# A change to a kernel

A Trainium2 kernel in raw Bass. Each change is traced through the code before it is run; then its result is given, and at the end why.

## The inputs

From the reference program:

~~~python
kernel_name = 'mk_flamingo_gated_d1_seqx_r4_3f2243'
~~~

The reference program's inputs, by name, type and shape:

~~~text
x: float32 [8, 112, 512]
ctx_2048: float32 [8, 375, 512]
g_xattn: float32 [1]
g_ffn: float32 [1]
L0_xattn_ln_w: float32 [512]
L0_xattn_ln_b: float32 [512]
L0_xattn_wq: float32 [2048, 512]
L0_xattn_wq_scale: float32 []
L0_xattn_q_in_scale: float32 [512]
L0_xattn_wqx: float32 [2048, 512]
L0_xattn_wqx_scale: float32 []
L0_xattn_qx_in_scale: float32 [512]
L0_xattn_wk: float32 [1024, 512]
L0_xattn_wk_scale: float32 []
L0_xattn_k_in_scale: float32 [512]
L0_xattn_wv: float32 [1024, 512]
L0_xattn_wv_scale: float32 []
L0_xattn_v_in_scale: float32 [512]
L0_xattn_w_kv_x: float32 [2048, 512]
L0_xattn_qln_w: float32 [128]
L0_xattn_qln_b: float32 [128]
L0_xattn_kln_w: float32 [128]
L0_xattn_kln_b: float32 [128]
L0_xattn_qxln_w: float32 [128]
L0_xattn_qxln_b: float32 [128]
L0_xattn_kxln_w: float32 [128]
L0_xattn_kxln_b: float32 [128]
L0_xattn_wproj: float32 [512, 4096]
L0_xattn_proj_w_scale: float32 []
L0_xattn_proj_in_scale: float32 []
L0_xattn_proj_smooth: float32 [4096]
L0_ffn_Wr: float32 [512, 8]
L0_ffn_Wg: float32 [8, 512, 512]
L0_ffn_Wu: float32 [8, 512, 512]
L0_ffn_Wd: float32 [8, 512, 512]
~~~

## The kernel

This version passes the check below. Parts that the changes do not touch are left out, as marked.

~~~python
from contextlib import ExitStack
import concourse.bass as bass
from concourse import mybir
F32 = mybir.dt.float32
F32R = mybir.dt.float32r
BF16 = mybir.dt.bfloat16
U16 = mybir.dt.uint16
U32 = mybir.dt.uint32
ALU = mybir.AluOpType
ACT = mybir.ActivationFunctionType
AX = mybir.AxisListType.X
P = 128
B, T, D = 8, 112, 512
TC, NC = 375, 3
CT = TC // NC
KB = D // P
NH, G, HD = 16, 8, 128
HPG = NH // G
GP = 4
HP = NH // GP
NT = B * T
EX, FF = 8, 512
FB = FF // P
HALF = NT // 2
EPS = 1e-5
SCALE = float(HD) ** -0.5
FP8_MAX = 448.0
CQ, CQX, CK, CKX, CVX, CV = 0, 512, 1024, 1280, 1536, 1792
WC = 2048
LNC = 1536
V_LNW, V_LNB, V_SQ, V_SQX, V_SK, V_SV = 0, 4, 8, 12, 16, 20
V_QW, V_QB, V_KW, V_KB, V_QXW, V_QXB, V_KXW, V_KXB = range(24, 32)
NV = 32
S_WQ, S_WQX, S_WK, S_WV, S_PIN, S_PW, S_GX, S_GF = range(8)
def transformer_block(nc, x, ctxT, vecs, scalars, smooth, w_in, wproj, Wr, Wg, Wu, Wd, out):
    catd = nc.dram_tensor("cat_scratch", (GP * B, P, 8 * T), BF16)
    cat_w = catd.ap() if hasattr(catd, "ap") else catd
    with ExitStack() as top:
        def sb(ctx, name, shape, dt=F32):
            return ctx.enter_context(nc.sbuf_tensor(name, shape, dt))
        def ps(ctx, name, shape, dt=F32):
            return ctx.enter_context(nc.psum_tensor(name, shape, dt))
        def sem(ctx, name):
            return ctx.enter_context(nc.semaphore(name))
# ... lines 45 to 53 left out
            smi = sb(c, "smi", [P, GP, 8])
            wsc = sb(c, "wsc", [P, 4, KB])
            wmul = sb(c, "wmul", [P, KB, LNC // HD])
# ... lines 57 to 72 left out
def quantise_inputs(nc, c, sb, ps, sem, x, vecs, scalars, smooth, vec, scal, gate, proj_scale,
# ... lines 74 to 102 left out
    def _(sp):
        sp.dma_start(vec[:, :], vecs).then_inc(vec_in, 16)
        sp.dma_start(scal[:, :], scalars.partition_broadcast(P)).then_inc(vec_in, 16)
        sp.dma_start(smr[:, :, :], smooth).then_inc(vec_in, 16)
        for b in range(B):
            sp.dma_start(xs[0:T, b, :], x[b]).then_inc(x_in[b], 16)
    @block.gpsimd
    def _(pool):
        pool.memset(ident[:, :], 0.0).then_inc(pool_self, 1)
        pool.memset(mhalf[:, :], -0.5).then_inc(pool_self, 1)
        pool.memset(epst[:, :], EPS).then_inc(pool_self, 1)
        pool.wait_ge(pool_self, 3)
        pool.affine_select(out=ident[:, :], in_=ident[:, :], compare_op=ALU.not_equal, fill=1.0,
                           base=0, pattern=[[-1, P]], channel_multiplier=1).then_inc(const_done, 1)
        for n, m in enumerate((mv, mv2)):
            pool.wait_ge(stat_done, n + 1)
            pool.tensor_tensor(rstd[0:T, n, :], m[0:T, :, 1], mhalf[0:T, 0:B],
                               ALU.pow).then_inc(rstd_done, 1)
    @block.scalar
    def _(act):
        act.wait_ge(vec_in, 48)
        act.activation(gate[:, :], scal[:, S_GX:S_GF + 1], ACT.Tanh).then_inc(scal_done, 1)
        for n in range(2 * KB):
            k, h = n // 2, n % 2
            act.wait_ge(tr_done, n + 1)
            act.activation(hT[:, k, h * HALF:(h + 1) * HALF], pt[:, n % 2, 0:HALF], ACT.Identity,
                           bias=vec[:, V_LNB + k:V_LNB + k + 1],
                           scale=vec[:, V_LNW + k:V_LNW + k + 1]).then_inc(hT_done, 1)
        act.wait_ge(hT_done, 2 * KB)
        act.wait_ge(inv_done, 1)
        for n in range(4):
            if n >= 2:
                act.wait_ge(round_done, n - 1)
            for k in range(KB):
                last = act.activation(yq[:, n % 2, k, :], hT[:, k, :], ACT.Copy, scale=inv[:, n, k:k + 1])
            last.then_inc(y_done, 1)
    @block.tensor
    def _(pe):
        pe.wait_ge(const_done, 1)
        pe.wait_ge(norm_done, 1)
        for n in range(2 * KB):
            k, h = n // 2, n % 2
            if n >= 2:
                pe.wait_ge(hT_done, n - 1)
            for b in range(4):
                t = pe.transpose(pt[:, n % 2, b * T:(b + 1) * T], xs[0:T, 4 * h + b, k * P:(k + 1) * P],
                                 ident[0:T, 0:T])
            t.then_inc(tr_done, 1)
    @block.vector
    def _(v):
        count = [0]
        def link(ins):
            count[0] += 1
            ins.then_inc(dve, 1)
            v.wait_ge(dve, count[0])
# ... lines 158 to 163 left out
        link(last)
        v.tensor_scalar(mv[0:T, :, 1], mv[0:T, :, 1], EPS, None, ALU.add).then_inc(stat_done, 1)
        v.wait_ge(vec_in, 48)
        v.reciprocal(inv[:, :, :].rearrange("p a b -> p (a b)"), vec[:, V_SQ:V_SV + KB]).then_inc(inv_done, 1)
# ... lines 168 to 171 left out
        link(last)
        for n, (lo, hi) in enumerate(((0, 4), (4, 8), (8, 10))):
            last = v.tensor_scalar(wmul[:, :, lo:hi], wsc[:, n, :].unsqueeze(2).to_broadcast([P, KB, hi - lo]),
                                   1.0 / HD, None, ALU.mult)
        v.memset(wmul[:, :, 10:12], 1.0 / HD)
        for col in (V_KW, V_KB, V_KXW, V_KXB):
            last = v.tensor_scalar(vec[:, col:col + 1], vec[:, col:col + 1], SCALE, None, ALU.mult)
        link(last)
# ... lines 180 to 192 left out
        link(last)
        v.tensor_scalar(mv2[0:T, :, 1], mv2[0:T, :, 1], EPS, None, ALU.add).then_inc(stat_done, 1)
        v.wait_ge(rstd_done, 2)
        for b in range(B):
# ... lines 197 to 203 left out
def flat(ap):
    return ap.rearrange("p a b -> p (a b)")
# ... lines 206 to 211 left out
def attention(nc, c, sb, ps, sem, ctxT, w_in, catd, vec, ident, mhalf, epst, xq, smi, wsc, wmul):
    w_raw = sb(c, "w_raw", [P, KB, WC])
    w_hi = sb(c, "w_hi", [P, KB, WC], F32R)
    w_lo = sb(c, "w_lo", [P, KB, WC], F32R)
    w_mean = sb(c, "w_mean", [P, KB, LNC // HD])
    smg = sb(c, "smg", [P, 8])
# ... lines 218 to 251 left out
    w_in_done = sem(c, "w_in_done")
    w_seen = sem(c, "w_seen")
    c_in_done = [sem(c, f"c_in{k}") for k in range(NC)]
    w_cen = sem(c, "w_cen")
    wh_done = sem(c, "wh_done")
    wl_done = [sem(c, f"wl_done{k}") for k in range(KB)]
    ch_done = sem(c, "ch_done")
    cl_done = sem(c, "cl_done")
    xqs_done = sem(c, "xqs_done")
    pj_rdy = sem(c, "pj_rdy")
# ... lines 262 to 278 left out
    ya_done = sem(c, "ya_done")
    ct_done = sem(c, "ct_done")
    cat_out = sem(c, "cat_out")
    dv = sem(c, "dve_chain1")
    chp = sem(c, "dve_chain_w")
    block = c.enter_context(nc.Block())
    def passes(eng, prepare, step):
        with eng.Fori(0, GP) as gp:
            prepare(gp)
            s0 = gp * B
            step(gp, s0, 0, None)
            with eng.Fori(0, 3) as i:
                s = s0 + 2 * i
                step(gp, s + 1, 1, s)
                step(gp, s + 2, 0, s + 1)
            step(gp, s0 + 7, 1, s0 + 6)
            step(gp, None, 0, s0 + 7)
    @block.sync
    def _(sp):
        def load_w(gp, first=False):
            for k in range(KB):
                if not first:
                    sp.wait_ge(wl_done[k], gp + 1)
                    sp.wait_ge(wh_done, 4 * gp + k + 1)
                sp.dma_start(w_raw[:, k, :], w_in[gp, :, k, :]).then_inc(w_in_done, 16)
        def load_c(s, b, k):
            sp.wait_ge(ch_done, 3 * s + k + 1)
            sp.wait_ge(cl_done, 3 * s + k + 1)
            sp.dma_start(c_raw[:, k, :, :], ctxT[b, k]).then_inc(c_in_done[k], 16)
        def store(st):
            sp.wait_ge(ct_done, st + 1)
            sp.dma_start(catd[st], cat[:, :]).then_inc(cat_out, 16)
        load_w(0, first=True)
        for gp in range(GP):
            s0 = gp * B
            for b in range(2):
                for k in range(NC):
                    load_c(s0 + b, b, k)
                if gp > 0:
                    store(s0 + b - 2)
            if gp + 1 < GP:
                load_w(gp + 1)
            else:
                sp.sem_inc(w_in_done, 16 * KB)
            with sp.Fori(2, B) as b:
                for k in range(NC):
                    load_c(s0 + b, b, k)
                store(s0 + b - 2)
        store(GP * B - 2)
        store(GP * B - 1)
        sp.wait_ge(cat_out, 16 * GP * B)
    @block.gpsimd
    def _(pool):
        pool.sem_inc(cl_done, 3)
        pool.sem_inc(wl_done[KB - 1], 1)
        pool.sem_inc(va_done, 6)
        pool.sem_inc(rs_done, 6)
        def rstd(s, j):
            rows, lo, hi = STAT[j]
            pool.wait_ge(rd_done, 6 * (s + 1) + j + 1)
            pool.tensor_tensor(va[0:rows, lo:hi], ss[0:rows, lo:hi], epst[0:rows, lo:hi],
                               ALU.add).then_inc(va_done, 1)
            pool.wait_ge(va_done, 6 * (s + 1) + j + 1)
            pool.wait_ge(ln_done, 6 * s + j + 1)
            pool.tensor_tensor(rs[0:rows, lo:hi], va[0:rows, lo:hi], mhalf[0:rows, lo:hi],
                               ALU.pow).then_inc(rs_done, 1)
        def c_low(s, k):
            pool.wait_ge(ch_done, 3 * (s + 1) + k + 1)
            pool.wait_ge(pj_rdy, 6 * s + 4 + k)
            pool.tensor_tensor(flat(c_lo[:, k, :, :]), flat(c_raw[:, k, :, :]),
                               flat(c_hi[:, k, :, :]).bitcast(F32), ALU.subtract).then_inc(cl_done, 1)
        def prepare(gp):
            k = KB - 1
            pool.wait_ge(wh_done, 4 * (gp + 1) + k + 1)
            pool.tensor_tensor(w_lo[:, k, :], w_raw[:, k, :], w_hi[:, k, :].bitcast(F32),
                               ALU.subtract).then_inc(wl_done[k], 1)
        def step(gp, s, par, t):
            if s is None:
                return
            for j in range(3):
                c_low(s, j)
                rstd(s, j)
            for j in range(3, 6):
                rstd(s, j)
        passes(pool, prepare, step)
    @block.scalar
    def _(act):
        act.sem_inc(ch_done, 3)
        act.sem_inc(pj_done, 6)
        act.sem_inc(t_done, 5)
        act.sem_inc(es_done, 1)
        act.sem_inc(ex_done, 4)
        act.sem_inc(wh_done, 4)
        def prepare(gp):
            act.wait_ge(pj_rdy, 6 * B * gp + 6)
            for k in range(KB):
                act.wait_ge(w_cen, 4 * gp + k + 1)
                act.activation(w_hi[:, k, :], w_raw[:, k, :], ACT.Copy).then_inc(wh_done, 1)
        def c_high(s, k):
            act.wait_ge(c_in_done[k], 16 * (s + 1))
            act.wait_ge(pj_rdy, 6 * s + 4 + k)
            act.activation(flat(c_hi[:, k, :, :]), flat(c_raw[:, k, :, :]), ACT.Copy).then_inc(ch_done, 1)
        def take(s, j, par):
            bank = p_proj[:, j % 2, :]
            act.wait_ge(pj_rdy, 6 * (s + 1) + j + 1)
            act.wait_ge(tr_rdy, 10 * s + (j + 1 if j < 3 else 5))
            if j < 2:
                act.activation((nq, nqx)[j][0:T, :], bank[0:T, :], ACT.Copy)
                n, rows = 512, T
            elif j == 2:
                act.wait_ge(ou_rdy, 2 * s)
                act.activation(nk[0:T, :], bank[0:T, 0:256], ACT.Copy)
                act.activation(val[0:T, par, :], bank[0:T, 256:512], ACT.Copy)
                n, rows = 256, T
            else:
                act.activation(nkx[0:CT, j - 3, :], bank[0:CT, 0:256], ACT.Copy)
                act.activation(valx[0:CT, par, j - 3, :], bank[0:CT, 256:512], ACT.Copy)
                n, rows = 256, CT
            act.wait_ge(rd_done, 6 * (s + 1) + j - 1)
            act.activation(sq[0:rows, j % 2, 0:n], bank[0:rows, 0:n], ACT.Square,
                           scale=float(HD) ** -0.5).then_inc(pj_done, 1)
        def turned(t, n):
            act.wait_ge(tr_rdy, 10 * (t + 1) + n + 1)
            if n in (0, 2):
                act.wait_ge(ss_rdy, t + 1)
            else:
                act.wait_ge(sx_rdy, 4 * t + 4)
            dst = (qT[:, :], qxT[:, :], kT[:, :], kxT[:, 0, :], kxT[:, 1, :])[n]
            w, b = ((V_QW, V_QB), (V_QXW, V_QXB), (V_KW, V_KB), (V_KXW, V_KXB), (V_KXW, V_KXB))[n]
            act.activation(dst, p_tr[:, n % 2, 0:TURNED[n]], ACT.Identity, bias=vec[:, b:b + 1],
                           scale=vec[:, w:w + 1]).then_inc(t_done, 1)
        def exp_self(t):
            act.wait_ge(ms_done, t + 2)
# ... lines 412 to 417 left out
        def exp_cross(t, h):
            act.wait_ge(mx_done, 4 * (t + 1) + h + 1)
            act.wait_ge(tr_rdy, 10 * t + 7 + h)
            act.wait_ge(nx_done, 4 * t + h + 1)
            act.activation(pcross[0:T, h, :], p_cross[0:T, h % 2, 0:TC], ACT.Exp,
                           bias=nmax[0:T, 4 + h:5 + h], accum_out=lsum[0:T, 4 + h:5 + h]).then_inc(ex_done, 1)
        def step(gp, s, par, t):
            A, Q = s is not None, t is not None
            if Q: turned(t, 0)
            if Q: turned(t, 1)
            if A: take(s, 0, par)
            if A: c_high(s, 0)
            if Q: turned(t, 2)
            if Q: turned(t, 3)
            if A: take(s, 1, par)
            if Q: exp_self(t)
            if Q: turned(t, 4)
            if A: c_high(s, 1)
            if Q: exp_cross(t, 0)
            if Q: exp_cross(t, 1)
            if A: take(s, 2, par)
            if A: c_high(s, 2)
            if Q: exp_cross(t, 2)
            if Q: exp_cross(t, 3)
            if A: take(s, 3, par)
            if A: take(s, 4, par)
            if A: take(s, 5, par)
        passes(act, prepare, step)
    @block.tensor
    def _(pe):
        pe.sem_inc(pj_rdy, 6)
        pe.sem_inc(tr_rdy, 10)
        pe.sem_inc(ss_rdy, 1)
        pe.sem_inc(sx_rdy, 4)
        pe.sem_inc(ou_rdy, 2)
        def project(s, j, gp=None):
            pe.wait_ge(pj_done, 6 * (s + 1) + j - 1)
            bank = p_proj[:, j % 2, :]
            if j == 0:
                pe.wait_ge(xqs_done, s + 1)
            if j < 3:
                for n, o, lo, w in (((0, 0, CQ, 512),), ((1, 0, CQX, 512),),
                                    ((2, 0, CK, 256), (3, 256, CV, 256)))[j]:
                    for i in range(2 * KB):
                        k = i // 2
                        if gp is not None and i % 2 == 0:
                            pe.wait_ge(wh_done, 4 * (gp + 1) + k + 1)
                            pe.wait_ge(wl_done[k], gp + 2)
                        m = pe.matmul(bank[0:T, o:o + w], xqs[:, n, k, :], (w_hi, w_lo)[i % 2][:, k, lo:lo + w],
                                      start=(i == 0), stop=(i == 2 * KB - 1))
            else:
                ch = j - 3
                pe.wait_ge(ch_done, 3 * (s + 1) + ch + 1)
                pe.wait_ge(cl_done, 3 * (s + 1) + ch + 1)
                for i in range(3 * KB):
                    k = i // 3
                    a, w = ((c_hi, w_hi), (c_hi, w_lo), (c_lo, w_hi))[i % 3]
                    m = pe.matmul(bank[0:CT, :], a[:, ch, k, :], w[:, k, CKX:CV],
                                  start=(i == 0), stop=(i == 3 * KB - 1))
            m.then_inc(pj_rdy, 1)
        def bank_free(t, n):
            if n < 2:
# ... lines 480 to 484 left out
        def turn(t, n):
            pe.wait_ge(ln_done, 6 * (t + 1) + (1, 2, 3, 6, 6)[n])
            bank_free(t, n)
            if n < 3:
                src = (nq, nqx, nk)[n]
                for h in range((4, 4, 2)[n]):
                    m = pe.transpose(p_tr[:, n % 2, h * T:(h + 1) * T], src[0:T, h * P:(h + 1) * P],
                                     ident[0:T, 0:T])
            else:
                for k in range(NC):
                    m = pe.transpose(p_tr[:, n % 2, k * CT:(k + 1) * CT],
                                     nkx[0:CT, k, (n - 3) * P:(n - 2) * P], ident[0:CT, 0:CT])
            m.then_inc(tr_rdy, 1)
# ... lines 498 to 504 left out
        def score_cross(t, h):
            pe.wait_ge(t_done, 5 * (t + 1) + 4 + h // HPG)
            pe.wait_ge(ex_done, 4 * (t + 1) + h - 1)
            pe.matmul(p_cross[0:T, h % 2, 0:TC], qxT[:, h * T:(h + 1) * T], kxT[:, h // HPG, :],
                      start=True, stop=True).then_inc(sx_rdy, 1)
        def turn_self(t):
            pe.wait_ge(ns_done, t + 2)
# ... lines 512 to 515 left out
        def turn_cross(t, h):
            pe.wait_ge(nx_done, 4 * (t + 1) + h + 1)
            bank_free(t, 6 + h)
            for k in range(NC):
                m = pe.transpose(p_tr[0:CT, h % 2, k * T:(k + 1) * T], pcross[0:T, h, k * CT:(k + 1) * CT],
                                 ident[0:T, 0:T])
            m.then_inc(tr_rdy, 1)
        def outputs(t, g, par):
            pe.wait_ge(pt_done, 5 * (t + 1) + (3, 5)[g])
            pe.wait_ge(pj_done, 6 * (t + 1) + 6)
            pe.wait_ge(ya_done, 2 * (t + 1) + g)
            pe.matmul(p_out[:, 0:HPG * T], val[0:T, par, g * P:(g + 1) * P],
                      flat(pselfT[0:T, HPG * g:HPG * (g + 1), :]), start=True, stop=True)
            for k in range(NC):
                m = pe.matmul(p_out[:, HPG * T:2 * HPG * T], valx[0:CT, par, k, g * P:(g + 1) * P],
                              flat(pcrossT[0:CT, k, HPG * g:HPG * (g + 1), :]),
                              start=(k == 0), stop=(k == NC - 1))
            m.then_inc(ou_rdy, 1)
        def step(gp, s, par, t):
            A, Q = s is not None, t is not None
            if A: project(s, 0, None if Q else gp)
            if Q: turn(t, 0)
            if Q: turn(t, 1)
            if A: project(s, 1)
            if Q: turn(t, 2)
            if Q: turn(t, 3)
            if A: project(s, 2)
            if Q: score_self(t)
            if Q: score_cross(t, 0)
            if Q: score_cross(t, 1)
            if Q: turn(t, 4)
            if A: project(s, 3)
            if Q: turn_self(t)
            if Q: turn_cross(t, 0)
            if Q: score_cross(t, 2)
            if Q: turn_cross(t, 1)
            if Q: score_cross(t, 3)
            if A: project(s, 4)
            if Q: outputs(t, 0, 1 - par)
            if Q: turn_cross(t, 2)
            if Q: turn_cross(t, 3)
            if A: project(s, 5)
            if Q: outputs(t, 1, 1 - par)
        passes(pe, lambda gp: None, step)
    @block.vector
    def _(v):
        v.sem_inc(rd_done, 6)
# ... lines 563 to 568 left out
        v.sem_inc(ya_done, 2)
        for k in range(KB - 1):
            v.sem_inc(wl_done[k], 1)
        CH, CHP = 9, 8
        SEG = ((CQ, CQX, 0, 4), (CQX, CK, 4, 8), (CK, CKX, 8, 10))
        def centre(g, k):
            raw = w_raw[:, k, :]
            heads = raw[:, 0:LNC].rearrange("p (h d) -> p h d", d=HD)
            v.tensor_reduce(w_mean[:, k, :], heads, AX, ALU.add).then_inc(chp, 1)
            v.wait_ge(chp, CHP * g + 2 * k + 1)
            v.tensor_tensor(w_mean[:, k, :], w_mean[:, k, :], wmul[:, k, :], ALU.mult).then_inc(chp, 1)
            v.wait_ge(chp, CHP * g + 2 * k + 2)
            for n, (lo, hi, h0, h1) in enumerate(SEG):
                mean = w_mean[:, k, h0:h1].unsqueeze(2).to_broadcast([P, h1 - h0, HD])
                v.scalar_tensor_tensor(out=heads[:, h0:h1, :], in0=heads[:, h0:h1, :],
                                       scalar=wsc[:, n, k:k + 1], in1=mean, op0=ALU.mult, op1=ALU.subtract)
            v.tensor_tensor(heads[:, 10:12, :], heads[:, 10:12, :],
                            w_mean[:, k, 10:12].unsqueeze(2).to_broadcast([P, 2, HD]), ALU.subtract)
            v.tensor_scalar(raw[:, CV:WC], raw[:, CV:WC], wsc[:, 3, k:k + 1], None,
                            ALU.mult).then_inc(w_cen, 1)
        def loaded(g):
            v.wait_ge(w_in_done, 16 * KB * (g + 1))
            v.sem_inc(w_seen, 1)
        def prepare(gp):
            v.wait_ge(ya_done, 2 * B * gp + 2)
            v.tensor_copy(smg[:, :], smi[:, gp, :])
            for k in range(KB - 1):
                v.wait_ge(wh_done, 4 * (gp + 1) + k + 1)
                v.wait_ge(pj_rdy, 6 * B * gp + 6)
                v.tensor_tensor(w_lo[:, k, :], w_raw[:, k, :], w_hi[:, k, :].bitcast(F32),
                                ALU.subtract).then_inc(wl_done[k], 1)
        def inputs(s, b):
            v.wait_ge(pj_rdy, 6 * s + 3)
            for n in range(4):
                last = v.tensor_copy(xqs[:, n, :, :], xq[:, n, :, bass.ds(b * T, T)])
            last.then_inc(xqs_done, 1)
        def sums(s, j):
            rows, lo, hi = STAT[j]
            v.wait_ge(pj_done, 6 * (s + 1) + j + 1)
            v.wait_ge(va_done, 6 * s + j + 1)
            v.tensor_reduce(ss[0:rows, lo:hi],
                            sq[0:rows, j % 2, 0:(hi - lo) * HD].rearrange("p (h d) -> p h d", d=HD),
                            AX, ALU.add).then_inc(rd_done, 1)
        def scale(s, j):
            rows, lo, hi = STAT[j]
            v.wait_ge(rs_done, 6 * (s + 1) + j + 1)
            buf = (nq[0:T, :], nqx[0:T, :], nk[0:T, :], nkx[0:CT, 0, :], nkx[0:CT, 1, :], nkx[0:CT, 2, :])[j]
            buf = buf.rearrange("p (h d) -> p h d", d=HD)
            v.tensor_tensor(buf, buf, rs[0:rows, lo:hi].unsqueeze(2).to_broadcast([rows, hi - lo, HD]),
                            ALU.mult).then_inc(ln_done, 1)
        def max_self(t):
            v.wait_ge(ss_rdy, t + 2)
            v.wait_ge(es_done, t + 1)
            v.tensor_reduce(nmax[0:T, 0:HP], p_self[0:T, 0:HP * T].rearrange("p (h d) -> p h d", d=T),
                            AX, ALU.max, negate=True).then_inc(ms_done, 1)
        def norm_self(t):
            v.wait_ge(es_done, t + 2)
            v.wait_ge(tr_rdy, 10 * t + 6)
            v.reciprocal(linv[0:T, 0:HP], lsum[0:T, 0:HP]).then_inc(dv, 1)
            v.wait_ge(dv, CH * t + 1)
            v.tensor_tensor(pself[0:T, :, :], pself[0:T, :, :],
                            linv[0:T, 0:HP].unsqueeze(2).to_broadcast([T, HP, T]), ALU.mult).then_inc(ns_done, 1)
        def max_cross(t, h):
            v.wait_ge(sx_rdy, 4 * (t + 1) + h + 1)
            v.wait_ge(ex_done, 4 * t + h + 1)
            v.tensor_reduce(nmax[0:T, 4 + h:5 + h], p_cross[0:T, h % 2, 0:TC], AX, ALU.max,
                            negate=True).then_inc(mx_done, 1)
        def norm_cross(t, h):
            v.wait_ge(ex_done, 4 * (t + 1) + h + 1)
            v.reciprocal(linv[0:T, 4 + h:5 + h], lsum[0:T, 4 + h:5 + h]).then_inc(dv, 1)
            v.wait_ge(dv, CH * t + 2 + h)
            v.tensor_scalar(pcross[0:T, h, :], pcross[0:T, h, :], linv[0:T, 4 + h:5 + h], None,
                            ALU.mult).then_inc(nx_done, 1)
        def take_self(t):
            v.wait_ge(tr_rdy, 10 * (t + 1) + 6)
            v.wait_ge(ou_rdy, 2 * t + 2)
            v.tensor_copy(flat(pselfT[0:T, :, :]), p_tr[0:T, 1, 0:HP * T]).then_inc(pt_done, 1)
        def take_cross(t, h):
            v.wait_ge(tr_rdy, 10 * (t + 1) + 7 + h)
            v.wait_ge(ou_rdy, 2 * t + 2)
            v.tensor_copy(pcrossT[0:CT, :, h, :],
                          p_tr[0:CT, h % 2, 0:NC * T].rearrange("p (k t) -> p k t", k=NC)).then_inc(pt_done, 1)
        def smoothed(t, g):
            v.wait_ge(ou_rdy, 2 * (t + 1) + g + 1)
            v.tensor_tensor(yb[:, g * 4 * T:(g + 1) * 4 * T].rearrange("p (a t) -> p a t", t=T),
                            p_out[:, 0:4 * T].rearrange("p (a t) -> p a t", t=T),
                            smg[:, 4 * g:4 * g + 4].unsqueeze(2).to_broadcast([P, 4, T]),
                            ALU.mult).then_inc(ya_done, 1)
        def rounded(t):
            v.wait_ge(ya_done, 2 * (t + 1) + 2)
            v.tensor_scalar(yb[:, :], yb[:, :], FP8_MAX, -FP8_MAX, ALU.min, ALU.max).then_inc(dv, 1)
            v.wait_ge(dv, CH * t + 6)
            v.tensor_scalar(ye[:, :].bitcast(U16), yb[:, :].bitcast(U16), 0x7F80, None,
                            ALU.bitwise_and).then_inc(dv, 1)
            v.wait_ge(dv, CH * t + 7)
            v.tensor_scalar(ye[:, :], ye[:, :], 2.0 ** -6, 1.5 * 2.0 ** 20, ALU.max, ALU.mult).then_inc(dv, 1)
            v.wait_ge(dv, CH * t + 8)
            v.tensor_tensor(ysum[:, :], yb[:, :], ye[:, :], ALU.add).then_inc(dv, 1)
            v.wait_ge(dv, CH * t + 9)
            v.wait_ge(cat_out, 16 * t)
            v.tensor_tensor(cat[:, :], ysum[:, :], ye[:, :], ALU.subtract).then_inc(ct_done, 1)
        def step(s, t, b_next, g=None, blocks=()):
            A, Q = s is not None, t is not None
            if A: sums(s, 0)
            if A: sums(s, 1)
            if Q: max_self(t)
            if A: scale(s, 0)
            if Q: norm_self(t)
            if Q: max_cross(t, 0)
            if Q: max_cross(t, 1)
            if Q: norm_cross(t, 0)
            if Q: norm_cross(t, 1)
            if Q: take_self(t)
            if A: sums(s, 2)
            if Q: take_cross(t, 0)
            if Q: max_cross(t, 2)
            if A: scale(s, 1)
            if Q: take_cross(t, 1)
            if Q: max_cross(t, 3)
            if A: scale(s, 2)
            if A and b_next is not None: inputs(s + 1, b_next)
            if Q: norm_cross(t, 2)
            if Q: norm_cross(t, 3)
            if A: sums(s, 3)
            if Q: smoothed(t, 0)
            if Q: take_cross(t, 2)
            if Q: take_cross(t, 3)
            if A: scale(s, 3)
            if A: sums(s, 4)
            if Q: smoothed(t, 1)
            if A: scale(s, 4)
            for k in blocks:
                centre(g, k)
            if A: sums(s, 5)
            if A: scale(s, 5)
            if Q: rounded(t)
        loaded(0)
        for k in range(KB):
            centre(0, k)
        with v.Fori(0, GP) as gp:
            prepare(gp)
            s0 = gp * B
            inputs(s0, 0)
            step(s0, None, 1)
            with v.Fori(0, 3) as i:
                s = s0 + 2 * i
                step(s + 1, s, 2 * i + 2)
                step(s + 2, s + 1, 2 * i + 3)
            loaded(gp + 1)
            step(s0 + 7, s0 + 6, None, gp + 1, (0, 1))
            step(None, s0 + 7, None, gp + 1, (2, 3))
STAT = ((T, 0, 4), (T, 4, 8), (T, 8, 10), (CT, 10, 12), (CT, 12, 14), (CT, 14, 16))
TURNED = (HP * T, HP * T, 2 * T, TC, TC)
def projection(nc, c, sb, ps, sem, x, wproj, catd, Wr, ident, mhalf, gate, proj_scale,
               x1, xT, xhi, xlo, coef):
    NB = 8
    w_raw = sb(c, "p_raw", [P, 4, D])
    w_hi = sb(c, "p_hi", [P, 2, D], F32R)
    w_lo = sb(c, "p_lo", [P, 2, D], F32R)
# ... lines 728 to 764 left out
    N = 2 * NB
    @block.sync
    def _(sp):
        sp.dma_start(xs[0:T, :, :], x.rearrange("b t d -> t b d")).then_inc(x_in, 16)
        sp.dma_start(wr[:, :, :], Wr.rearrange("(k p) e -> p k e", p=P)).then_inc(wr_in, 16)
        with sp.Fori(0, GP // 2) as i:
            for n in range(N):
                if n % NB == 0:
                    r = n // NB
                    sp.wait_ge(cr_done, N * i + NB * (r + 1))
                    sp.dma_start(cat[:, r, :, :], catd[bass.ds((2 * i + r) * B, B)].rearrange("b p n -> p b n")
                                 ).then_inc(cat_load[r], 16)
                sp.wait_ge(hi_done, N * (i + 1) + n - 3)
                sp.wait_ge(lo_done, N * (i + 1) + n - 3)
                sp.dma_start(w_raw[:, n % 4, :], wproj[2 * i + n // NB, n % NB]).then_inc(w_load[n % 4], 16)
    @block.gpsimd
    def _(pool):
        pool.iota(iota[:, :], pattern=[[1, EX]], base=0, channel_multiplier=0,
                  allow_small_or_imprecise_dtypes=True).then_inc(iota_done, 1)
        pool.wait_ge(stat_done, 1)
        pool.tensor_tensor(rstd[0:T, :], mv[0:T, :, 1], mhalf[0:T, 0:B], ALU.pow).then_inc(rstd_done, 1)
    @block.scalar
    def _(act):
        act.sem_inc(hi_done, N)
        with act.Fori(0, GP // 2) as i:
            for n in range(N):
                act.wait_ge(w_load[n % 4], 64 * i + 16 * (n // 4 + 1))
                act.wait_ge(mm_done, N * (i + 1) + n - 1)
                act.activation(w_hi[:, n % 2, :], w_raw[:, n % 4, :], ACT.Copy).then_inc(hi_done, 1)
        for n in range(2 * KB):
            k, h = n // 2, n % 2
            act.wait_ge(tr_done, n + 1)
            act.activation(xT[:, k, h * HALF:(h + 1) * HALF], acc[:, n % 2, 0:HALF], ACT.Copy).then_inc(xT_done, 1)
            act.activation(xhi[:, k, h * HALF:(h + 1) * HALF], acc[:, n % 2, 0:HALF], ACT.Copy).then_inc(xh_done, 1)
        act.wait_ge(lg_cen, 1)
        act.activation(pr[0:T, :, :], lg[0:T, :, :], ACT.Exp).then_inc(ex_done, 1)
    @block.tensor
    def _(pe):
        pe.sem_inc(mm_done, N)
        def block_of(i, n, first=False, last=False):
            pe.wait_ge(hi_done, N * (i + 1) + n + 1)
            pe.wait_ge(lo_done, N * (i + 1) + n + 1)
            pe.wait_ge(cr_done, N * (i + 1) + n + 1)
            for b in range(B):
                for part, w in enumerate((w_hi, w_lo)):
                    m = pe.matmul(acc[0:T, b, :], catr[:, n % 2, b, :], w[:, n % 2, :],
                                  start=(first and part == 0), stop=(last and part == 1),
                                  skip_group_check=True)
            m.then_inc(mm_done, 1)
        for n in range(N):
            block_of(0, n, first=(n == 0))
        for n in range(N):
            block_of(1, n, last=(n == N - 1))
        pe.wait_ge(norm_done, 1)
        for n in range(2 * KB):
            k, h = n // 2, n % 2
            if n >= 2:
                pe.wait_ge(xh_done, n - 1)
                pe.wait_ge(xl_done, n - 1)
            for b in range(4):
                t = pe.transpose(acc[:, n % 2, b * T:(b + 1) * T], xs[0:T, 4 * h + b, k * P:(k + 1) * P],
                                 ident[0:T, 0:T])
            t.then_inc(tr_done, 1)
        pe.wait_ge(xT_done, 2 * KB)
        pe.wait_ge(wr_in, 16)
        for b in range(B):
            for k in range(KB):
                m = pe.matmul(acc[0:T, 2, b * EX:(b + 1) * EX], xT[:, k, b * T:(b + 1) * T], wr[:, k, :],
                              start=(k == 0), stop=(k == KB - 1))
        m.then_inc(lg_rdy, 1)
# ... lines 835 to 848 left out
        def link(ins):
            count[0] += 1
            ins.then_inc(dve, 1)
            v.wait_ge(dve, count[0])
# ... lines 853 to 905 left out
def experts(nc, c, sb, ps, sem, Wg, Wu, Wd, x1, xhi, xlo, coef, out):
    raw = [sb(c, f"raw_{n}", [P, KB, FF]) for n in "gud"]
    hi = [sb(c, f"hi_{n}", [P, KB, FF], F32R) for n in "gud"]
    lo = [sb(c, f"lo_{n}", [P, KB, FF], F32R) for n in "gud"]
# ... lines 910 to 930 left out
    W = (Wg, Wu, Wd)
    @block.sync
    def _(sp):
        with sp.Fori(0, EX) as e:
            for n in range(3):
                sp.wait_ge(h_done[n], e + 1)
                sp.wait_ge(l_done[n], e + 1)
                sp.dma_start(raw[n][:, :, :], W[n][e].rearrange("(k p) f -> p k f", p=P)
                             ).then_inc(w_load[n], 16)
        for b in range(B):
            sp.wait_ge(ac_done, 8 * EX + b + 1)
            sp.dma_start(out[b], x1[0:T, b, :]).then_inc(stored, 16)
        sp.wait_ge(stored, 16 * B)
    @block.scalar
    def _(act):
        for n in range(3):
            act.sem_inc(h_done[n], 1)
        act.sem_inc(sg_done, 8)
        act.sem_inc(hh_done, 8)
        def split(e, n):
            act.wait_ge(w_load[n], 16 * (e + 1))
            if n < 2:
                act.wait_ge(gu_rdy, 8 * e + 8)
            else:
                act.wait_ge(dn_rdy, 8 * e + 8)
            act.activation(flat(hi[n][:, :, :]), flat(raw[n][:, :, :]), ACT.Copy).then_inc(h_done[n], 1)
        def silu(e, m):
            act.wait_ge(gu_rdy, 8 * (e + 1) + m + 1)
            act.wait_ge(hm_done, 8 * (e + 1) + m - 1)
            act.activation(sg[:, m % 2, :], pg[:, m % 2, 0:HALF], ACT.Silu).then_inc(sg_done, 1)
        def high(e, m):
            act.wait_ge(hm_done, 8 * (e + 1) + m + 1)
            act.wait_ge(dn_rdy, 8 * e + 8)
            act.activation(hhi[:, m % FB, m // FB * HALF:(m // FB + 1) * HALF], hf[:, m % 2, :],
                           ACT.Copy).then_inc(hh_done, 1)
        def expert(e, last=False):
            silu(e, 0)
            split(e, 2)
            for m in range(1, 8):
                high(e, m - 1)
                silu(e, m)
            high(e, 7)
            if not last:
                split(e + 1, 0)
                split(e + 1, 1)
        split(0, 0)
        split(0, 1)
        with act.Fori(0, EX - 1) as e:
            expert(e)
        expert(EX - 1, last=True)
    @block.tensor
    def _(pe):
        pe.sem_inc(gu_rdy, 8)
        pe.sem_inc(dn_rdy, 8)
        with pe.Fori(0, EX) as e:
            for m in range(8):
                f, h = m % FB, m // FB
                if m == 0:
                    for n in range(2):
                        pe.wait_ge(h_done[n], e + 2)
                        pe.wait_ge(l_done[n], e + 2)
                pe.wait_ge(hm_done, 8 * (e + 1) + m - 1)
                for n, bank in ((0, pg), (1, pu)):
                    for i in range(3 * KB):
                        k = i // 3
                        w, a = ((hi, xhi), (hi, xlo), (lo, xhi))[i % 3]
                        mm = pe.matmul(bank[:, m % 2, 0:HALF], w[n][:, k, f * P:(f + 1) * P],
                                       a[:, k, h * HALF:(h + 1) * HALF], start=(i == 0), stop=(i == 3 * KB - 1))
                mm.then_inc(gu_rdy, 1)
            pe.wait_ge(h_done[2], e + 2)
            pe.wait_ge(l_done[2], e + 2)
            for b in range(B):
                if b % 4 == 0:
                    pe.wait_ge(hl_done, 8 * (e + 1) + 4 + b)
                pe.wait_ge(ac_done, 8 * (e + 1) + b - 1)
                for i in range(3 * FB):
                    k = i // 3
                    a, w = ((hhi, hi), (hhi, lo), (hlo, hi))[i % 3]
                    mm = pe.matmul(pd[0:T, b % 2, :], a[:, k, b * T:(b + 1) * T], w[2][:, k, :],
                                   start=(i == 0), stop=(i == 3 * FB - 1))
                mm.then_inc(dn_rdy, 1)
    @block.vector
    def _(v):
        for n in range(3):
            v.sem_inc(l_done[n], 1)
        v.sem_inc(hm_done, 8)
        v.sem_inc(hl_done, 8)
        v.sem_inc(ac_done, 8)
        def split(e, n):
            v.wait_ge(h_done[n], e + 2)
            v.tensor_tensor(flat(lo[n][:, :, :]), flat(raw[n][:, :, :]), flat(hi[n][:, :, :]).bitcast(F32),
                            ALU.subtract).then_inc(l_done[n], 1)
        def product(e, m):
            v.wait_ge(sg_done, 8 * (e + 1) + m + 1)
            v.wait_ge(hh_done, 8 * (e + 1) + m - 1)
            v.tensor_tensor(hf[:, m % 2, :], sg[:, m % 2, :], pu[:, m % 2, 0:HALF], ALU.mult).then_inc(hm_done, 1)
        def low(e, m):
            v.wait_ge(hh_done, 8 * (e + 1) + m + 1)
            cols = slice(m // FB * HALF, (m // FB + 1) * HALF)
            v.tensor_tensor(hlo[:, m % FB, cols], hf[:, m % 2, :], hhi[:, m % FB, cols].bitcast(F32),
                            ALU.subtract).then_inc(hl_done, 1)
        def add(e, b):
            v.wait_ge(dn_rdy, 8 * (e + 1) + b + 1)
            if b == 0:
                v.wait_ge(ce_done, e + 1)
            v.scalar_tensor_tensor(out=x1[0:T, b, :], in0=pd[0:T, b % 2, :], scalar=ce[0:T, b:b + 1],
                                   in1=x1[0:T, b, :], op0=ALU.mult, op1=ALU.add).then_inc(ac_done, 1)
        def expert(e, last=False):
            v.wait_ge(ac_done, 8 * e + 8)
            v.tensor_copy(ce[0:T, :], coef[0:T, :, bass.ds(e, 1)].rearrange("p b e -> p (b e)")
                          ).then_inc(ce_done, 1)
            product(e, 0)
            split(e, 2)
            for m in range(1, 8):
                low(e, m - 1)
                product(e, m)
            low(e, 7)
            add(e, 0)
            add(e, 1)
            if not last:
                split(e + 1, 0)
            add(e, 2)
            add(e, 3)
            if not last:
                split(e + 1, 1)
            for b in range(4, B):
                add(e, b)
        split(0, 0)
        split(0, 1)
        with v.Fori(0, EX - 1) as e:
            expert(e)
        expert(EX - 1, last=True)
def kernel(**inputs):
# ... lines 1064 to 1067 left out
    L = "L0_xattn_"
    def channels(v):
        return v.reshape(KB, P).T
# ... lines 1071 to 1092 left out
    for name, v in arrays.items():
        v = np.ascontiguousarray(v)
        feed[f"in_{name}"] = v
        args.append(nc.dram_tensor(f"in_{name}", v.shape, mybir.dt.from_np(v.dtype), kind="ExternalInput").ap())
    o = nc.dram_tensor("out_0", (B, T, D), F32, kind="ExternalOutput").ap()
# ... lines 1098 to 1101 left out
~~~

## The check

Each version is built for the chip and then run in the instruction-level simulator with its race detector on. The run must end, and the outputs must be finite and agree with the reference within bounds. A version can fail by a data race, a semaphore race, a deadlock, NaN or inf, wrong values, a read of memory that it has not written, or a refusal by the build. The simulator fills memory that was never written with NaN and refuses most reads of bytes that still belong to an earlier tile. The race detector takes semaphore waits and drains, with what follows from them, as order. Queue order serves between TensorE's matmuls and transposes, except in the row-tile case below; on another engine it does not order a compute instruction's write after an earlier compute instruction's read, whatever the distance. It also counts as data races, when nothing orders them, two engines on one PSUM bank and 32-partition quadrant, reads included; two matmuls from different row tiles of one tiling mode into one bank and quadrant; and two Pool instructions in which different Q7 cores both read or both write the same 16 partitions, the cores being counted from each operand's start partition. A wait on an engine's compute instruction covers its earlier compute instructions. Most reads of SBUF or PSUM bytes last written under another tensor's name are refused, padding included.

## Change 1, to the kernel above

~~~diff
--- before.py
+++ after.py
@@ -172,8 +172,8 @@
         link(last)
         for n, (lo, hi) in enumerate(((0, 4), (4, 8), (8, 10))):
             last = v.tensor_scalar(wmul[:, :, lo:hi], wsc[:, n, :].unsqueeze(2).to_broadcast([P, KB, hi - lo]),
-                                   1.0 / HD, None, ALU.mult)
-        v.memset(wmul[:, :, 10:12], 1.0 / HD)
+                                   -1.0 / HD, None, ALU.mult)
+        v.memset(wmul[:, :, 10:12], -1.0 / HD)
         for col in (V_KW, V_KB, V_KXW, V_KXB):
             last = v.tensor_scalar(vec[:, col:col + 1], vec[:, col:col + 1], SCALE, None, ALU.mult)
         link(last)
@@ -252,6 +252,8 @@
     w_in_done = sem(c, "w_in_done")
     w_seen = sem(c, "w_seen")
     c_in_done = [sem(c, f"c_in{k}") for k in range(NC)]
+    w_sum = sem(c, "w_sum")
+    w_mu = sem(c, "w_mu")
     w_cen = sem(c, "w_cen")
     wh_done = sem(c, "wh_done")
     wl_done = [sem(c, f"wl_done{k}") for k in range(KB)]
@@ -280,19 +282,26 @@
     ct_done = sem(c, "ct_done")
     cat_out = sem(c, "cat_out")
     dv = sem(c, "dve_chain1")
-    chp = sem(c, "dve_chain_w")
     block = c.enter_context(nc.Block())
-    def passes(eng, prepare, step):
-        with eng.Fori(0, GP) as gp:
-            prepare(gp)
+    def passes(eng, step):
+        step(0, 0, None, 0, True, None)
+        def batches(gp):
             s0 = gp * B
-            step(gp, s0, 0, None)
             with eng.Fori(0, 3) as i:
                 s = s0 + 2 * i
-                step(gp, s + 1, 1, s)
-                step(gp, s + 2, 0, s + 1)
-            step(gp, s0 + 7, 1, s0 + 6)
-            step(gp, None, 0, s0 + 7)
+                step(s + 1, 1, s, gp + 1, False, i)
+                step(s + 2, 0, s + 1, gp + 1, False, None)
+            step(s0 + 7, 1, s0 + 6, gp + 1, False, 3)
+        with eng.Fori(0, GP - 1) as gp:
+            batches(gp)
+            step(gp * B + B, 0, gp * B + 7, gp + 1, True, None)
+        s0 = (GP - 1) * B
+        with eng.Fori(0, 3) as i:
+            s = s0 + 2 * i
+            step(s + 1, 1, s, None, False, None)
+            step(s + 2, 0, s + 1, None, False, None)
+        step(s0 + 7, 1, s0 + 6, None, False, None)
+        step(None, 0, s0 + 7, None, False, None)
     @block.sync
     def _(sp):
         def load_w(gp, first=False):
@@ -318,8 +327,6 @@
                     store(s0 + b - 2)
             if gp + 1 < GP:
                 load_w(gp + 1)
-            else:
-                sp.sem_inc(w_in_done, 16 * KB)
             with sp.Fori(2, B) as b:
                 for k in range(NC):
                     load_c(s0 + b, b, k)
@@ -347,12 +354,14 @@
             pool.wait_ge(pj_rdy, 6 * s + 4 + k)
             pool.tensor_tensor(flat(c_lo[:, k, :, :]), flat(c_raw[:, k, :, :]),
                                flat(c_hi[:, k, :, :]).bitcast(F32), ALU.subtract).then_inc(cl_done, 1)
-        def prepare(gp):
+        def w_low(g):
             k = KB - 1
-            pool.wait_ge(wh_done, 4 * (gp + 1) + k + 1)
+            pool.wait_ge(wh_done, 4 * (g + 1) + k + 1)
             pool.tensor_tensor(w_lo[:, k, :], w_raw[:, k, :], w_hi[:, k, :].bitcast(F32),
                                ALU.subtract).then_inc(wl_done[k], 1)
-        def step(gp, s, par, t):
+        def step(s, par, t, g, first, k):
+            if first:
+                w_low(g)
             if s is None:
                 return
             for j in range(3):
@@ -360,7 +369,7 @@
                 rstd(s, j)
             for j in range(3, 6):
                 rstd(s, j)
-        passes(pool, prepare, step)
+        passes(pool, step)
     @block.scalar
     def _(act):
         act.sem_inc(ch_done, 3)
@@ -369,11 +378,26 @@
         act.sem_inc(es_done, 1)
         act.sem_inc(ex_done, 4)
         act.sem_inc(wh_done, 4)
-        def prepare(gp):
-            act.wait_ge(pj_rdy, 6 * B * gp + 6)
-            for k in range(KB):
-                act.wait_ge(w_cen, 4 * gp + k + 1)
-                act.activation(w_hi[:, k, :], w_raw[:, k, :], ACT.Copy).then_inc(wh_done, 1)
+        act.sem_inc(w_cen, 4)
+        def centre(g, k):
+            act.wait_ge(w_mu, 4 * g + k + 1)
+            act.sem_inc(w_seen, 1)
+            block_k = bass.ds(k, 1)
+            for h in range(LNC // HD):
+                cols = w_raw[:, block_k, h * HD:(h + 1) * HD].rearrange("p a b -> p (a b)")
+                mean = w_mean[:, block_k, h:h + 1].rearrange("p a b -> p (a b)")
+                if h < CKX // HD:
+                    n = 0 if h < CQX // HD else 1 if h < CK // HD else 2
+                    act.activation(cols, cols, ACT.Identity, bias=mean,
+                                   scale=wsc[:, n, block_k])
+                else:
+                    act.activation(cols, cols, ACT.Identity, bias=mean)
+            cols = w_raw[:, block_k, CV:WC].rearrange("p a b -> p (a b)")
+            act.activation(cols, cols, ACT.Copy, scale=wsc[:, 3, block_k]).then_inc(w_cen, 1)
+        def w_high(g, k):
+            act.wait_ge(pj_rdy, 6 * B * g + 6)
+            act.wait_ge(w_cen, 4 * (g + 1) + k + 1)
+            act.activation(w_hi[:, k, :], w_raw[:, k, :], ACT.Copy).then_inc(wh_done, 1)
         def c_high(s, k):
             act.wait_ge(c_in_done[k], 16 * (s + 1))
             act.wait_ge(pj_rdy, 6 * s + 4 + k)
@@ -421,28 +445,40 @@
             act.wait_ge(nx_done, 4 * t + h + 1)
             act.activation(pcross[0:T, h, :], p_cross[0:T, h % 2, 0:TC], ACT.Exp,
                            bias=nmax[0:T, 4 + h:5 + h], accum_out=lsum[0:T, 4 + h:5 + h]).then_inc(ex_done, 1)
-        def step(gp, s, par, t):
-            A, Q = s is not None, t is not None
+        def step(s, par, t, g, first, k):
+            A, Q = s is not None and not first, t is not None
             if Q: turned(t, 0)
             if Q: turned(t, 1)
+            if first: w_high(g, 0)
             if A: take(s, 0, par)
             if A: c_high(s, 0)
             if Q: turned(t, 2)
             if Q: turned(t, 3)
+            if first: w_high(g, 1)
             if A: take(s, 1, par)
             if Q: exp_self(t)
             if Q: turned(t, 4)
             if A: c_high(s, 1)
+            if first: w_high(g, 2)
             if Q: exp_cross(t, 0)
             if Q: exp_cross(t, 1)
+            if first: w_high(g, 3)
             if A: take(s, 2, par)
             if A: c_high(s, 2)
             if Q: exp_cross(t, 2)
             if Q: exp_cross(t, 3)
             if A: take(s, 3, par)
+            if k is not None: centre(g, k)
             if A: take(s, 4, par)
             if A: take(s, 5, par)
-        passes(act, prepare, step)
+            if first:
+                for j in range(3):
+                    c_high(s, j)
+                for j in range(6):
+                    take(s, j, par)
+        for k in range(KB):
+            centre(0, k)
+        passes(act, step)
     @block.tensor
     def _(pe):
         pe.sem_inc(pj_rdy, 6)
@@ -450,7 +486,7 @@
         pe.sem_inc(ss_rdy, 1)
         pe.sem_inc(sx_rdy, 4)
         pe.sem_inc(ou_rdy, 2)
-        def project(s, j, gp=None):
+        def project(s, j, g=None):
             pe.wait_ge(pj_done, 6 * (s + 1) + j - 1)
             bank = p_proj[:, j % 2, :]
             if j == 0:
@@ -460,9 +496,9 @@
                                     ((2, 0, CK, 256), (3, 256, CV, 256)))[j]:
                     for i in range(2 * KB):
                         k = i // 2
-                        if gp is not None and i % 2 == 0:
-                            pe.wait_ge(wh_done, 4 * (gp + 1) + k + 1)
-                            pe.wait_ge(wl_done[k], gp + 2)
+                        if g is not None and i % 2 == 0:
+                            pe.wait_ge(wh_done, 4 * (g + 1) + k + 1)
+                            pe.wait_ge(wl_done[k], g + 2)
                         m = pe.matmul(bank[0:T, o:o + w], xqs[:, n, k, :], (w_hi, w_lo)[i % 2][:, k, lo:lo + w],
                                       start=(i == 0), stop=(i == 2 * KB - 1))
             else:
@@ -531,9 +567,9 @@
                               flat(pcrossT[0:CT, k, HPG * g:HPG * (g + 1), :]),
                               start=(k == 0), stop=(k == NC - 1))
             m.then_inc(ou_rdy, 1)
-        def step(gp, s, par, t):
-            A, Q = s is not None, t is not None
-            if A: project(s, 0, None if Q else gp)
+        def step(s, par, t, g, first, k):
+            A, Q = s is not None and not first, t is not None
+            if A: project(s, 0)
             if Q: turn(t, 0)
             if Q: turn(t, 1)
             if A: project(s, 1)
@@ -551,12 +587,17 @@
             if Q: turn_cross(t, 1)
             if Q: score_cross(t, 3)
             if A: project(s, 4)
+            if first: project(s, 0, g)
             if Q: outputs(t, 0, 1 - par)
             if Q: turn_cross(t, 2)
             if Q: turn_cross(t, 3)
             if A: project(s, 5)
+            if first: project(s, 1)
             if Q: outputs(t, 1, 1 - par)
-        passes(pe, lambda gp: None, step)
+            if first:
+                for j in range(2, 6):
+                    project(s, j)
+        passes(pe, step)
     @block.vector
     def _(v):
         v.sem_inc(rd_done, 6)
@@ -569,34 +610,25 @@
         v.sem_inc(ya_done, 2)
         for k in range(KB - 1):
             v.sem_inc(wl_done[k], 1)
-        CH, CHP = 9, 8
-        SEG = ((CQ, CQX, 0, 4), (CQX, CK, 4, 8), (CK, CKX, 8, 10))
-        def centre(g, k):
-            raw = w_raw[:, k, :]
-            heads = raw[:, 0:LNC].rearrange("p (h d) -> p h d", d=HD)
-            v.tensor_reduce(w_mean[:, k, :], heads, AX, ALU.add).then_inc(chp, 1)
-            v.wait_ge(chp, CHP * g + 2 * k + 1)
-            v.tensor_tensor(w_mean[:, k, :], w_mean[:, k, :], wmul[:, k, :], ALU.mult).then_inc(chp, 1)
-            v.wait_ge(chp, CHP * g + 2 * k + 2)
-            for n, (lo, hi, h0, h1) in enumerate(SEG):
-                mean = w_mean[:, k, h0:h1].unsqueeze(2).to_broadcast([P, h1 - h0, HD])
-                v.scalar_tensor_tensor(out=heads[:, h0:h1, :], in0=heads[:, h0:h1, :],
-                                       scalar=wsc[:, n, k:k + 1], in1=mean, op0=ALU.mult, op1=ALU.subtract)
-            v.tensor_tensor(heads[:, 10:12, :], heads[:, 10:12, :],
-                            w_mean[:, k, 10:12].unsqueeze(2).to_broadcast([P, 2, HD]), ALU.subtract)
-            v.tensor_scalar(raw[:, CV:WC], raw[:, CV:WC], wsc[:, 3, k:k + 1], None,
-                            ALU.mult).then_inc(w_cen, 1)
-        def loaded(g):
+        CH = 9
+        def w_means(g, k):
+            mean = w_mean[:, bass.ds(k, 1), :].rearrange("p a b -> p (a b)")
             v.wait_ge(w_in_done, 16 * KB * (g + 1))
+            v.wait_ge(w_cen, 4 * g + k + 1)
             v.sem_inc(w_seen, 1)
-        def prepare(gp):
-            v.wait_ge(ya_done, 2 * B * gp + 2)
-            v.tensor_copy(smg[:, :], smi[:, gp, :])
-            for k in range(KB - 1):
-                v.wait_ge(wh_done, 4 * (gp + 1) + k + 1)
-                v.wait_ge(pj_rdy, 6 * B * gp + 6)
-                v.tensor_tensor(w_lo[:, k, :], w_raw[:, k, :], w_hi[:, k, :].bitcast(F32),
-                                ALU.subtract).then_inc(wl_done[k], 1)
+            v.tensor_reduce(mean, w_raw[:, bass.ds(k, 1), 0:LNC].rearrange("p a (h d) -> p (a h) d", d=HD),
+                            AX, ALU.add).then_inc(w_sum, 1)
+            v.wait_ge(w_sum, 4 * g + k + 1)
+            v.tensor_tensor(mean, mean, wmul[:, bass.ds(k, 1), :].rearrange("p a b -> p (a b)"),
+                            ALU.mult).then_inc(w_mu, 1)
+        def smooth_of(g):
+            v.wait_ge(ya_done, 2 * B * g + 2)
+            v.tensor_copy(smg[:, :], smi[:, bass.ds(g, 1), :].rearrange("p a b -> p (a b)"))
+        def w_low(g, k):
+            v.wait_ge(wh_done, 4 * (g + 1) + k + 1)
+            v.wait_ge(pj_rdy, 6 * B * g + 6)
+            v.tensor_tensor(w_lo[:, k, :], w_raw[:, k, :], w_hi[:, k, :].bitcast(F32),
+                            ALU.subtract).then_inc(wl_done[k], 1)
         def inputs(s, b):
             v.wait_ge(pj_rdy, 6 * s + 3)
             for n in range(4):
@@ -667,18 +699,20 @@
             v.wait_ge(dv, CH * t + 9)
             v.wait_ge(cat_out, 16 * t)
             v.tensor_tensor(cat[:, :], ysum[:, :], ye[:, :], ALU.subtract).then_inc(ct_done, 1)
-        def step(s, t, b_next, g=None, blocks=()):
-            A, Q = s is not None, t is not None
+        def step(s, b_next, t, g, first, k):
+            A, Q = s is not None and not first, t is not None
             if A: sums(s, 0)
             if A: sums(s, 1)
             if Q: max_self(t)
             if A: scale(s, 0)
+            if first: w_low(g, 0)
             if Q: norm_self(t)
             if Q: max_cross(t, 0)
             if Q: max_cross(t, 1)
             if Q: norm_cross(t, 0)
             if Q: norm_cross(t, 1)
             if Q: take_self(t)
+            if first: w_low(g, 1)
             if A: sums(s, 2)
             if Q: take_cross(t, 0)
             if Q: max_cross(t, 2)
@@ -689,6 +723,7 @@
             if A and b_next is not None: inputs(s + 1, b_next)
             if Q: norm_cross(t, 2)
             if Q: norm_cross(t, 3)
+            if first: w_low(g, 2)
             if A: sums(s, 3)
             if Q: smoothed(t, 0)
             if Q: take_cross(t, 2)
@@ -697,26 +732,38 @@
             if A: sums(s, 4)
             if Q: smoothed(t, 1)
             if A: scale(s, 4)
-            for k in blocks:
-                centre(g, k)
+            if k is not None: w_means(g, k)
             if A: sums(s, 5)
             if A: scale(s, 5)
             if Q: rounded(t)
-        loaded(0)
+            if first:
+                smooth_of(g)
+                for j in range(6):
+                    sums(s, j)
+                    if j > 0:
+                        scale(s, j - 1)
+                    if j == 3:
+                        inputs(s + 1, b_next)
+                scale(s, 5)
         for k in range(KB):
-            centre(0, k)
-        with v.Fori(0, GP) as gp:
-            prepare(gp)
+            w_means(0, k)
+        inputs(0, 0)
+        step(0, 1, None, 0, True, None)
+        with v.Fori(0, GP - 1) as gp:
             s0 = gp * B
-            inputs(s0, 0)
-            step(s0, None, 1)
             with v.Fori(0, 3) as i:
                 s = s0 + 2 * i
-                step(s + 1, s, 2 * i + 2)
-                step(s + 2, s + 1, 2 * i + 3)
-            loaded(gp + 1)
-            step(s0 + 7, s0 + 6, None, gp + 1, (0, 1))
-            step(None, s0 + 7, None, gp + 1, (2, 3))
+                step(s + 1, 2 * i + 2, s, gp + 1, False, i)
+                step(s + 2, 2 * i + 3, s + 1, gp + 1, False, None)
+            step(s0 + 7, 0, s0 + 6, gp + 1, False, 3)
+            step(s0 + 8, 1, s0 + 7, gp + 1, True, None)
+        s0 = (GP - 1) * B
+        with v.Fori(0, 3) as i:
+            s = s0 + 2 * i
+            step(s + 1, 2 * i + 2, s, None, False, None)
+            step(s + 2, 2 * i + 3, s + 1, None, False, None)
+        step(s0 + 7, None, s0 + 6, None, False, None)
+        step(None, None, s0 + 7, None, False, None)
 STAT = ((T, 0, 4), (T, 4, 8), (T, 8, 10), (CT, 10, 12), (CT, 12, 14), (CT, 14, 16))
 TURNED = (HP * T, HP * T, 2 * T, TC, TC)
 def projection(nc, c, sb, ps, sem, x, wproj, catd, Wr, ident, mhalf, gate, proj_scale,
~~~

### Trace

1. The hunks in order.
- quantise_inputs: `wmul` is filled with `wsc` times `-1.0 / HD`, and columns 10:12 are memset to `-1.0 / HD`.
- Semaphores: `w_sum` and `w_mu` are added, and `chp` is removed.
- `passes`: no `prepare`. There is a peeled first step, `batches(gp)` for GP-1 passes with a `k` argument (i = 0, 1, 2, then 3), a joined "first" step, and a peeled last pass.
- SP: the final `sem_inc(w_in_done, 16 * KB)` is removed.
- Pool: `prepare` becomes `w_low(g)` at the start of a first step.
- ACT: gains `sem_inc(w_cen, 4)`, `centre(g, k)` writing `w_raw` from `w_mean` and `wsc`, and `w_high`. The calls sit inside `step`.
- PE: `project` takes `g`, and first-step projections are spread out.
- DVE: `centre` becomes `w_means`. `smooth_of` and `w_low` move into `step`, and the loop is rearranged to match.

2. Sign of the mean. `w_mean` becomes -(sum)·wsc/HD, and ACT computes scale·x + bias, which is wsc·x - wsc·mean. Heads 10 and 11 use scale 1 with bias -mean. These equal the former `mult, subtract` values. CV:WC is scaled by `wsc[:, 3, block_k]`. The arithmetic holds.

3. Operands of the new activations. Bias and scale are [P,1] fp32 SBUF columns, and in and out are [P,128] or [P,256] in SBUF. An ACTIVATE takes per-partition pointer scale and bias, as the Trainium skill's page "ScalarE: Activation LUTs" states. `ACT.Copy` with a pointer scale already appears for `yq`. Legal.

4. Prologue counts for g=0. Does `w_means(0, k)` get through? It waits `w_in_done` >= 64, which is met by the four loads of `load_w(0, first=True)`. It also waits `w_cen` >= 1..4, met by `act.sem_inc(w_cen, 4)`. `w_sum` is awaited at k+1, and each tensor_reduce adds one. `w_mu` ends at 4. ACT's `centre(0, k)` waits `w_mu` >= 1..4 and brings `w_cen` to 8. `w_high(0, k)` waits `w_cen` >= 5..8 and `pj_rdy` >= 6, and the seed is 6. All are met.

5. First step, s=0. PE `project(0, 0, 0)` waits `xqs_done` >= 1, given by `inputs(0, 0)`, which comes before the DVE step. It also waits `wh_done` >= 5..8 and `wl_done[k]` >= 2, given by `w_high`, the DVE `w_low` and Pool's `w_low`. ACT then runs `c_high(0, j)` and `take(0, j)`. DVE runs `sums(0, j)` with `scale(0, j-1)` behind it, and `take(0, j)` needs `rd_done` >= 6 + j - 1, which is `sums(0, j-2)`. `inputs(1, 1)` at j == 3 waits `pj_rdy` >= 9, met after `project(0, 2)`. Afterwards `pj_done` = 12 and `rd_done` = 12. This step ends.

6. Reuse of `w_raw` by `load_w(1)`. SP waits `wl_done[k]` >= 2 and `wh_done` >= 4 + k + 1, that is, the last readers `w_low(0)` and `w_high(0, k)`. `centre(0, k)` and the DVE reduce precede these through `w_cen` and `w_mu`. `w_mean[:, k]` is rewritten for g=1 only after `w_cen` >= 5 + k, which is `centre(0, k)`. The order is complete. `load_w(1)` itself needs `load_c(1, …)`, whose waits are `ch_done` >= 4..6 and `cl_done` >= 4..6, given by s=0.

7. First loop step: gp=0, i=0, so s=1, t=0, g=1, k=0 on both engines. The ACT order near the end is:
`if A: take(s, 3, par)`, `if k is not None: centre(g, k)`, `if A: take(s, 4, par)`.
The DVE order is:
`if A: sums(s, 4)`, `if Q: smoothed(t, 1)`, `if A: scale(s, 4)`, `if k is not None: w_means(g, k)`.
Question: can `centre(1, 0)` be satisfied before `take(1, 4)` runs?

8. ACT's wait is `act.wait_ge(w_mu, 4 * g + k + 1)`, which is 5. `w_mu` stands at 4 from the prologue, and its only increment is the second instruction of `w_means`. The fifth increment is therefore `w_means(1, 0)`, which stands after `sums(1, 4)` on DVE.

9. `sums(1, 4)` waits `pj_done` >= 6·2 + 4 + 1 = 17. `pj_done` is the seed 6, plus 6 from s=0, plus `take(1, 0)` to `take(1, 3)`, which makes 16. The 17th is the `then_inc(pj_done, 1)` at the end of `take(1, 4)`, which ACT's stream holds behind the wait on `w_mu`. ACT thus waits for DVE and DVE for ACT. Could the wait be an off-by-one from seeding? `act.sem_inc(pj_done, 6)` is the only seed, and the s=0 sums used 7..12 exactly, so 17 is right. The cycle is closed.

10. Could another path free it? PE `project(1, 4)` needs `pj_done` >= 15 and succeeds, while `project(1, 5)` needs 16 and can also run. Neither raises `pj_done` or `w_mu`. Pool reaches `rstd(1, 4)` and waits `rd_done`. Nothing helps. Bodies left out (`exp_self`, `bank_free`, `score_self`, `turn_self`, `quantise_inputs`) cannot reorder these two printed queues.

11. Remaining places. `smooth_of(g)` waits `ya_done` >= 16g + 2, after the last `smoothed` of the prior pass. `w_high(g, k)` waits `pj_rdy` >= 48g + 6, the last projection of the prior pass, issued in the step before. The removed SP increment served only a fifth `loaded`, and no wait above 256 remains. `w_seen` is now raised by two engines, but no printed line waits on it.

12. Weighing. No unordered access was found in the prologue or in s=0. At s=1 the wait on `w_mu` >= 5 and the wait on `pj_done` >= 17 form a cycle that every schedule meets, well before any output is written. The forecast is a deadlock.

Verdict before the run: it deadlocks (chance of passing: 2 in 100).

### Result

The version deadlocked.

~~~text
DeadlockException: Deadlock detected!
simulate(): machine quiescent with 6 timeline(s) still parked — deadlock:
  Core 0: DVE waits for ACT, ACT waits for DVE.
  The program has branches, so an instruction said to be still to come may never run.
  Core 0: DVE is stuck at I-4627 (RegisterAlu, just before kernel.py:641): pj_done (Sem138) is 16 and must be >= 17. ACT I-1348 (Activation, kernel.py:422) adds 1 on each pass of its loop, and ACT is stuck in that loop at I-1469; 41 more instructions would add to it.
  Core 0: ACT is stuck at I-1469 (EventSemaphore, just before kernel.py:391): w_mu (Sem127) is 4 and must be >= 5. DVE I-4665 (TensorTensor, kernel.py:622) would add 1, but comes 11 instructions after I-4627, where DVE is stuck; 1 more instruction would add to it.
  Core 0: SP is stuck at I-7927 (FusedRegOps, just before kernel.py:319): ct_done (Sem156) is 0 and must be >= 1. DVE I-4697 (TensorTensor, kernel.py:701) would add 1, but comes 25 instructions after I-4627, where DVE is stuck; 7 more instructions would add to it.
  Core 0: PL is stuck at I-757 (TensorTensor, kernel.py:346): rd_done (Sem139) is 16 and must be >= 17. DVE I-4453 (TensorReduce, kernel.py:641) adds 1 on each pass of its loop, and DVE is stuck in that loop at I-4627; 41 more instructions would add to it.
  Core 0: PE is stuck at I-2935 (EventSemaphore, just before kernel.py:502): pj_done (Sem138) is 16 and must be >= 17. ACT I-1348 (Activation, kernel.py:422) adds 1 on each pass of its loop, and ACT is stuck in that loop at I-1469; 41 more instructions would add to it.
~~~

## Trying a fix

Steps 8 and 9 found it: ACT is stuck at `w_mu` 4 of 5 in `centre(1, 0)`, DVE at `pj_done` 16 of 17 in `sums(1, 4)`. The repair must let `take(s, 4, par)` precede that wait; moving `centre` does so without disturbing DVE.

~~~diff
--- before.py
+++ after.py
@@ -469,6 +469,6 @@
             if Q: exp_cross(t, 3)
             if A: take(s, 3, par)
+            if A: take(s, 4, par)
             if k is not None: centre(g, k)
-            if A: take(s, 4, par)
             if A: take(s, 5, par)
             if first:
~~~

`take(s, 4)` needs only `sums(s, 2)` and `project(s, 4)`, so `pj_done` reaches 17 and DVE goes on to `w_means`. Before it stands `smoothed(t, 1)`, whose `outputs(t, 1)` follows `project(s, 5)`; that needs `take(s, 3)`, already done. The four `centre` calls still precede the next `w_high`. The joined first step at s=8 has not run yet and may hide a race, but its printed counts agree. Chance of passing: 88 in 100.

The patched version passed the check.

The run confirms that the deadlock is gone and that the later passes, with the joined first steps, end without a race or wrong values; the patched version was not run on a chip. It cures the fault and adds no wait, giving up the earlier place of `centre`. By the printed waits, moving `w_means` to just ahead of `sums(s, 4)` would also serve, so the "must" of the try is too strong; that version was not run. The forecast's "needs only" is false: `take(s, 4)` also waits for `tr_rdy` >= 10s + 5, a wait that `take(s, 3)` has already met.

## Why change 1 failed

The rule comes from the code: each stream meets its waits in issue order, so no wait may need, through the queues of other engines, an instruction that stands behind it. Before the change DVE did the whole centring, and ACT met `w_cen` only in `prepare`, at the start of each pass. On a chip the same unsatisfiable waits would hang; the Trainium skill's page "Debugging Trainium Hangs" lists such a set of waits as a cause.

The trace in hindsight. The forecast was right, and steps 7 to 9 decided it. The message also bears out step 10: Pool is parked in `rstd(1, 4)`, and PE had passed `project(1, 5)`, since its wait belongs to `project(2, 0)`, 6·3 + 0 - 1. Step 10 names left-out bodies but uses the printed queues, so nothing decisive rested on a guess. Step 1 is wrong in one detail: the four `centre(0, k)` calls on ACT stand before `passes(act, step)`, not inside `step`. The failing run stopped at s=1 and did not exercise the later-pass counts of step 11; the patched version ran through them and passed.

To carry over. When work is split across two in-order engines inside a software pipeline, compare where each stream waits for the other: the producer call must stand before any wait that only the consumer's later instructions can satisfy, checked from the first trip on with the seeds counted.
